# A change to a kernel

A Trainium2 kernel in raw Bass. Each change is traced through the code before it is run; then its result is given, and at the end why.

## The inputs

From the reference program:

~~~python
kernel_name = 'mk_early_fusion_d2_tok_img1024_r4_8a9f63'
~~~

The reference program's inputs, by name, type and shape:

~~~text
x: float32 [32, 3, 96, 96]
txt: float32 [32, 32, 256]
L0_tok_W: float32 [256, 768]
L0_tok_b: float32 [256]
L0_attn_Wq: float32 [256, 256]
L0_attn_bq: float32 [256]
L0_attn_Wk: float32 [256, 256]
L0_attn_bk: float32 [256]
L0_attn_Wv: float32 [256, 256]
L0_attn_bv: float32 [256]
L0_attn_Wo: float32 [256, 256]
L0_attn_bo: float32 [256]
L0_ffn_router_w: float32 [64, 256]
L0_ffn_e_bias: float32 [64]
L0_ffn_Wg: float32 [64, 256, 128]
L0_ffn_Wu: float32 [64, 256, 128]
L0_ffn_Wd: float32 [64, 128, 256]
L0_ffn_SWg: float32 [256, 256]
L0_ffn_SWu: float32 [256, 256]
L0_ffn_SWd: float32 [256, 256]
L1_attn_W_A: float32 [16, 256]
L1_attn_W_V: float32 [256, 256]
L1_attn_W_O: float32 [256, 256]
L1_attn_b_O: float32 [256]
L1_ffn_W1: float32 [8, 256, 1024]
L1_ffn_b1: float32 [8, 1024]
L1_ffn_W2: float32 [8, 1024, 256]
L1_ffn_b2: float32 [8, 256]
L1_ffn_Wr: float32 [256, 8]
L1_ffn_br: float32 [8]
~~~

## The kernel

This version passes the check below. Parts that the changes do not touch are left out, as marked.

~~~python
import concourse.bass as bass
from concourse import mybir
from contextlib import ExitStack
import numpy as np
P = 128
D = 256
DC = D // P
B = 32
NPATCH = 36
NTXT = 32
S = NPATCH + NTXT
T = B * S
# ... lines 13 to 15 left out
H = 16
HD = D // H
HC = H // DC
WINDOW = 64
NEG = -1e30
EPS = 1e-5
E0, K0, I0 = 64, 8, 128
G0, KG = 8, 4
SCALE0 = 2.5
# ... lines 25 to 30 stand in the diff
PAIRS = 2
SLOTS0 = FULL0 + PAIRS * ROUNDS0
assert FULL0 * P == T * K0 and 2 * (SLOTS0 - FULL0) >= E0
ORDER0 = [("full", 0), ("full", 1), ("pair", 0), ("full", 2), ("pair", 1),
          ("full", 3), ("full", 4), ("full", 5), ("full", 6), ("full", 7)]
# ... lines 36 to 43 left out
for pair in range(PAIRS1):
    ORDER1.insert(3 + 5 * pair, [(len(WHOLE1) + side, FULL1 + 2 * pair + side) for side in range(2)])
NDFT = 2 * S - 1
NF = S
TOK0 = T // 2
EBLK = 8
ABLK = 4
UNITS = ABLK * DC
# ... lines 52 to 64 left out
def constants():
    f = np.arange(NF)[None, :]
    j = np.arange(S)[:, None]
    turn = 2 * np.pi * (f * j % NDFT) / NDFT
    weight = np.where(np.arange(NF) == 0, 1.0, 2.0)[:, None] / NDFT
    q = np.arange(S)[:, None]
    k = np.arange(S)[None, :]
    p = np.arange(P)[:, None]
    g = np.arange(G0)
    parts_of = p + P * np.arange(2)[None, :]
    parts = {
        "ident": np.eye(P),
        "before": (p < np.arange(P)[None, :]) * 1.0,
        "iota": np.tile(np.arange(SLOTS0)[None, :], (P, 1)),
        "token": p + P * np.arange(NT)[None, :] - TOK0,
        "token_1": (lambda v: v + (v >= 0))(p + P * np.arange(NT)[None, :] - TOK0),
        "beyond": 4.0 * T + p,
        "slot_tile": p + P * np.arange(2)[None, :],
# ... lines 83 to 89 stand in the diff
        "part_half_1": np.where(p < FULL1, -1, p - FULL1),
        "fwd_re": np.cos(turn),
        "fwd_im": -np.sin(turn),
        "inv_re": (np.cos(turn).T * weight),
# ... lines 94 to 105 left out
def early_fusion(nc, a, out, upto=99):
    ctx = ExitStack()
    with ctx:
        k = {}
        def sb(name, shape, dt=fp32, stack=ctx):
            return stack.enter_context(nc.sbuf_tensor(name, shape, dt))
# ... lines 112 to 114 left out
        _, at = constants()
# ... lines 116 to 121 left out
        _, w2, b1, b2 = late_weights
# ... lines 123 to 128 left out
        def const(name, cols=None):
            c, r, n = at[name]
            return cst[0:r, c:c + (cols or n)]
        k["const"] = const
# ... lines 133 to 137 left out
        for n, stage in enumerate(stages):
# ... lines 139 to 150 left out
def embed_and_norm(nc, a, k):
# ... lines 152 to 155 left out
    BATCHES = list(zip([0] + ENDS[:-1], ENDS))
    with ExitStack() as st:
        sb = lambda n, s, d=fp32: k["sb"](n, s, d, st)
# ... lines 159 to 165 left out
        ps = st.enter_context(nc.psum_tensor("emb_ps", [P, 2, 512], fp32))
# ... lines 167 to 180 left out
        with nc.Block() as block:
            @block.sync
            def _(sp):
# ... lines 184 to 196 left out
                sp.dma_start(attn["bo"][:, :], a["bo"].broadcast_to([P, D])).then_inc(attn_in, 16)
            @block.scalar
            def _(act):
# ... lines 200 to 213 left out
                def root(i):
                    lo, hi = BATCHES[i]
                    act.wait_ge(measured, hi)
                    nc.scalar.activation(std[:, lo:hi], mv[:, lo:hi, 1], ACT.Sqrt, bias=eps[:, 0:1]).then_inc(rooted, 1)
# ... lines 218 to 281 left out
            def _(dve):
                for i in range(NB):
                    lo, hi = BATCHES[i]
                    for n in range(lo, hi + 2):
# ... lines 286 to 288 left out
                        if lo <= n - 1 < hi:
                            dve.wait_ge(placed, n)
                            nc.vector.bn_stats(stats[:, n - 1, :], h[:, n - 1, :]).then_inc(stated, 1)
                        if lo <= n - 2 < hi:
# ... lines 293 to 295 left out
                    nc.vector.reciprocal(rstd[:, lo:hi], std[:, lo:hi]).then_inc(inverted, 1)
                    dve.wait_ge(measured, hi)
                    dve.wait_ge(inverted, i + 1)
                    for t in range(lo, hi):
                        nc.vector.tensor_scalar(xn[:, t, :], h[:, t, :], mv[:, t, 0:1], rstd[:, t:t + 1],
                                                ALU.subtract, ALU.mult).then_inc(normed, 1)
def window_attention(nc, a, k, m, aT, wo):
    h, xT = k["h"], k["xT"]
    ident = k["const"]("ident")
    NBLK = B // ABLK
    CB = ABLK * S
    TILE = 2 * HD
    BANK = HC // 2 * TILE + HD
    def head_cols(c, m):
        bank = 2 * c + m // (HC // 2)
        first = bank * BANK - bank % 2 * HD + m % (HC // 2) * TILE
        return slice(first, first + TILE)
    with ExitStack() as st:
        sb = lambda n, s, d=fp32: k["sb"](f"wa_{n}", s, d, st)
        wq, wk, wv, bq, bk, bv, bo = (k["attn"][n] for n in ("wq", "wk", "wv", "bq", "bk", "bv", "bo"))
        w_in = k["attn_in"]
# ... lines 317 to 323 stand in the diff
        probsT = sb("probsT", [S, 2, HC, S])
        peak = sb("peak", [S, 2, HC])
# ... lines 326 to 332 stand in the diff
        (block_copied, keys_spread, vals_set, scored, masked, turned, weighted, jobs_done, jobs_moved, placed,
         peaked, shifted, exped, turn_moved, inverted, normalised, biased, ones_all) = sems(
            nc, k, "wa", "block_copied keys_spread vals_set scored masked turned weighted jobs_done "
            "jobs_moved placed peaked shifted exped turn_moved inverted normalised biased ones_all")
        def four(ap):
            return ap.rearrange("q (g m) n -> q g m n", g=2)
        JOBS = [("k1", 1), ("q1", 1), ("v", 0), ("v", 1), ("v", 2), ("v", 3), ("k0", 0), ("q0", 0)]
        first_jobs, mid_jobs = list(enumerate(JOBS)), list(enumerate(JOBS))
        last_jobs = list(enumerate(JOBS[:-2])) + [None, None]
        n_first, n_mid = len(JOBS), len(JOBS)
        PRO = 2
        def job_count(blk, n):
            return PRO + n if isinstance(blk, int) and blk == 0 else PRO + n_first + (blk - 1) * n_mid + n
        def blocks(eng, body):
            body(0, first_jobs)
            with eng.Fori(1, NBLK - 1, 1) as blk:
                body(blk, mid_jobs)
            body(NBLK - 1, last_jobs)
        with nc.Block() as block:
            @block.sync
            def _(sp):
                sp.dma_start(wo[:, :, :], a["wo"]).then_inc(m["routing_in"], 16)
                sp.dma_start(m["router"][:, :, :], a["router"]).then_inc(m["routing_in"], 16)
                sp.dma_start(m["e_bias"][:, :], a["e_bias"].broadcast_to([P, E0])).then_inc(m["routing_in"], 16)
                sp.dma_start(m["up"][:, :, :], a["shared_up"]).then_inc(m["routing_in"], 16)
                sp.dma_start(m["down"][:, :, :], a["shared_down"]).then_inc(m["routing_in"], 16)
# ... lines 359 to 365 stand in the diff
                    nc.gpsimd.tensor_tensor(probs[:, slot4, :, :], probs[:, slot4, :, :],
                                            peak[:, slot2, :].unsqueeze(2).broadcast_to([S, HC, S]),
                                            ALU.subtract).then_inc(shifted, 1)
                def body(blk, table):
                    for step in range(UNITS):
                        c, b = step // ABLK, step % ABLK
                        if c == 0:
                            if isinstance(blk, int) and blk == 0:
                                pool.wait_ge(jobs_moved, PRO)
                            else:
                                pool.wait_ge(jobs_moved, job_count(blk, 0))
                        else:
                            pool.wait_ge(jobs_moved, job_count(blk, JOBS.index(("k1", 1)) + 1))
                        if not (isinstance(blk, int) and blk == 0 and step < 2):
# ... lines 380 to 386 stand in the diff
                        if step == 6 and table is not last_jobs:
                            pool.wait_ge(jobs_done, job_count(blk, JOBS.index(("v", 3)) + 1))
                            nc.gpsimd.tensor_copy(xb[:, :, :], xT[:, :, bass.ds((blk + 1) * CB, CB)])\
                                .then_inc(block_copied, 1)
                blocks(pool, body)
                shift(NBLK * UNITS - 1, 3, 1)
            @block.tensor
            def _(pe):
# ... lines 395 to 403 left out
                def do_job(blk, n, job):
                    kind, which = job
                    pe.wait_ge(jobs_moved, job_count(blk, n))
                    if kind == "v":
                        if which == 0:
                            pe.wait_ge(block_copied, blk + 1)
# ... lines 410 to 413 left out
                    else:
                        ahead = 0 if which else 1
                        project(wq if kind[0] == "q" else wk, which,
                                lambda c: xT[:, c, bass.ds((blk + ahead) * CB, CB)])
                def turn(unit, slot4, slot2, first):
# ... lines 419 to 421 left out
                    for hd in range(HC):
                        mm = nc.tensor.transpose(pturn[0:S, hd // 4, (hd % 4) * S:(hd % 4 + 1) * S],
                                                 probs[:, slot4, hd, :], ident[0:S, 0:S])
                    mm.then_inc(turned, 1)
                def weigh(unit, slot2, img, c, first):
# ... lines 427 to 431 left out
                    for sums in range(2):
                        for hd in range(HC):
                            rows = slice(hd % (HC // 2) * TILE, (hd % (HC // 2) + 1) * TILE)
                            late = hd // (HC // 2)
                            of = ones[:, late * HD:late * HD + TILE] if sums else vals[:, img, head_cols(c, hd)]
# ... lines 437 to 439 left out
                def body(blk, table):
                    start = isinstance(blk, int) and blk == 0
                    for step in range(UNITS):
                        c, b = step // ABLK, step % ABLK
# ... lines 444 to 458 stand in the diff
                            do_job(blk, *table[step])
                        unit = blk * UNITS + step
                        if not (start and step < 2):
                            turn(unit - 2, (step - 2) % 4, step % 2, start and step == 2)
                        if not (start and step < 3):
                            v = (step - 3) % UNITS
                            weigh(unit - 3, (step - 3) % 2, v % ABLK, v // ABLK, start and step == 3)
                blocks(pe, body)
                n_units = NBLK * UNITS
                for step in range(3):
                    if step < 2:
                        turn(n_units + step - 2, (step - 2) % 4, step % 2, False)
                    v = (step - 3) % UNITS
                    weigh(n_units + step - 3, (step - 3) % 2, v % ABLK, v // ABLK, False)
            @block.vector
            def _(dve):
# ... lines 475 to 481 left out
                        dve.wait_ge(placed, unit - 1)
                    nc.vector.tensor_tensor(outs[:, slot, :], pout[:, 0:S], invsum[:, slot, :], ALU.mult)\
                        .then_inc(normalised, 1)
                def body(blk, table):
# ... lines 486 to 500 stand in the diff
                        if not (start and step < 3):
                            normalise(unit - 3, (step - 3) % 2, start and step < 5)
                        if start:
                            for t in range(2 * step, 2 * step + 2):
# ... lines 505 to 508 left out
                nc.vector.memset(ones[:, HD:2 * HD], 0.0).then_inc(vals_set, 1)
                blocks(dve, body)
                add_bias(NT - 1)
                for step in range(3):
                    normalise(NBLK * UNITS + step - 3, (step - 3) % 2)
            @block.scalar
            def _(act):
                scale = float(HD) ** -0.5
                def move_job(blk, n, job):
                    kind, which = job
                    act.wait_ge(jobs_done, job_count(blk, n + 1))
                    if kind == "v":
                        if isinstance(blk, int) and blk == 0 and which == 0:
                            act.wait_ge(vals_set, 1)
                        by_tile = vals[:, which, :].rearrange("s (b x) -> s b x", x=BANK)[:, :, 0:HC // 2 * TILE]\
                            .rearrange("s b (j y) -> s b j y", y=TILE)
                        nc.scalar.activation(by_tile[:, :, :, 0:HD],
                                             pjob[0:S, 0:D].rearrange("s (b j v) -> s b j v", b=2 * DC, v=HD),
                                             ACT.Copy).then_inc(jobs_moved, 1)
                    else:
                        dst, bias = (qT, bq) if kind[0] == "q" else (kT, bk)
                        nc.scalar.activation(dst[:, which, :], pjob[:, 0:CB], ACT.Identity,
                                             bias=bias[:, which:which + 1]).then_inc(jobs_moved, 1)
                def place_out(blk, step):
                    back = (step - 4) % UNITS
                    c, b = back // ABLK, back % ABLK
                    at_blk = blk if step >= 4 else blk - 1
                    act.wait_ge(normalised, blk * UNITS + step - 3)
                    nc.scalar.activation(aT[:, c, bass.ds(at_blk * CB + b * S, S)], outs[:, step % 2, :], ACT.Identity,
                                         bias=bv[:, c:c + 1]).then_inc(placed, 1)
                def exp(unit, slot):
                    act.wait_ge(shifted, unit + 1)
                    nc.scalar.activation(probs[:, slot, :, :], probs[:, slot, :, :], ACT.Exp, scale=scale)\
                        .then_inc(exped, 1)
                def move_turned(unit, slot):
                    act.wait_ge(turned, unit + 1)
                    nc.scalar.activation(four(probsT[:, slot, :, :]),
# ... lines 546 to 549 left out
                nc.scalar.activation(qT[:, 0, :], pjob[:, 0:CB], ACT.Identity, bias=bq[:, 0:1]).then_inc(jobs_moved, 1)
                act.wait_ge(jobs_done, 2)
                nc.scalar.activation(kT[:, 0, :], pjob[:, 0:CB], ACT.Identity, bias=bk[:, 0:1]).then_inc(jobs_moved, 1)
                def body(blk, table):
                    start = isinstance(blk, int) and blk == 0
                    for step in range(UNITS):
                        unit = blk * UNITS + step
                        if not (start and step < 1):
                            exp(unit - 1, (step - 1) % 4)
                        if table[step]:
                            move_job(blk, *table[step])
                        if not (start and step < 2):
                            move_turned(unit - 2, step % 2)
                        if not (start and step < 4):
                            place_out(blk, step)
                blocks(act, body)
                n_units = NBLK * UNITS
                for step in range(4):
                    place_out(NBLK, step)
                    if step < 1:
                        exp(n_units - 1, 3)
                    if step < 2:
                        move_turned(n_units + step - 2, step % 2)
def places(k, st, name, E, K, n_slots):
    sb = lambda n, s, d=fp32: k["sb"](f"{name}_{n}", s, d, st)
    return dict(
        E=E, K=K, n_slots=n_slots, token="token" if K == K0 else "token_1",
        chosen=sb("chosen", [P, NT, E]),
        chosen_b=sb("chosen_b", [P, NT, E], bf16),
        before_b=sb("before_b", [P, P], bf16),
# ... lines 580 to 630 left out
def part_experts_1(nc, k, link, r, counted):
# ... lines 632 to 638 left out
    full, half = r["full_below"][:, :], r["half_below"][:, :]
# ... lines 640 to 642 left out
def one_hots_1(nc, dve, k, r, link, hot):
    vt = nc.vector.tensor_tensor
    iota = r["iota_h"]
    for lo, hi in HOT_PARTS:
# ... lines 647 to 651 left out
        vt(r["hi_hot"][:, lo:hi, :], r["hi_is"][:, lo:hi, :], wide(r["token_h"], SLOTS1), ALU.mult).then_inc(hot, 1)
def gather_table_1(nc, pe, r, ptable, hot, tabled):
    for part, (lo, hi) in enumerate(HOT_PARTS):
# ... lines 655 to 695 left out
def part_experts(nc, k, link, r, counted):
# ... lines 697 to 705 left out
    full, half = r["full_below"][:, :], r["half_below"][:, :]
# ... lines 707 to 712 left out
        mm = nc.tensor.matmul(prow[:, q * P:(q + 1) * P], r["tile_expert"][:, q:q + 1], k["const"]("ident"),
                              start=True, stop=True)
# ... lines 715 to 723 left out
        sb = lambda n, s, d=fp32: k["sb"](f"m0_{n}", s, d, st)
# ... lines 725 to 745 left out
def join_and_route(nc, k, m, r, aT, wo):
# ... lines 747 to 751 left out
    BATCHES = [(0, 2), (2, 6), (6, 10), (10, 14), (14, NT)]
    batch_of = {t: n for n, (lo, hi) in enumerate(BATCHES) for t in range(lo, hi)}
    with ExitStack() as rs:
# ... lines 755 to 786 left out
        with nc.Block() as block:
# ... lines 788 to 794 left out
            def _(pool):
                nc.gpsimd.memset(eps[:, :], EPS).then_inc(eps_set, 1)
                nc.gpsimd.tensor_copy(r["before_b"][:, :], k["const"]("before")).then_inc(set_up, 1)
                nc.gpsimd.memset(r["ones_b"][:, :], 1.0).then_inc(set_up, 1)
                nc.gpsimd.tensor_copy(r["iota_h"][:, :], k["const"]("iota")).then_inc(set_up, 1)
                nc.gpsimd.tensor_copy(group_before_h[:, :], k["const"]("group_before")).then_inc(set_up, 1)
# ... lines 801 to 819 left out
            def _(act):
# ... lines 821 to 825 left out
                for n, (lo, hi) in enumerate(BATCHES):
                    act.wait_ge(measured, hi)
                    nc.scalar.activation(std[:, lo:hi], mv[:, lo:hi, 1], ACT.Sqrt, bias=eps[:, 0:1]).then_inc(rooted, 1)
# ... lines 829 to 888 left out
                        nc.tensor.matmul(pcount[:, t0 // 8, 0:n * E0], r["before_b"][:, :],
                                         chosen_b[:, t0:t0 + n, :].rearrange("p t e -> p (t e)"), start=True, stop=False)
# ... lines 891 to 936 left out
            def _(dve):
# ... lines 938 to 946 left out
                def normalise(n):
                    lo, hi = BATCHES[n]
                    dve.wait_ge(rooted, n + 1)
                    nc.vector.reciprocal(rstd[:, lo:hi], std[:, lo:hi]).then_inc(inverted, 1)
# ... lines 951 to 988 left out
                four = lambda x: x[:, :, :].rearrange("p t (g o) -> p t g o", g=G0)
# ... lines 990 to 1056 left out
def expert_tiles_0(nc, a, k, ids, tile_expert_row, x_rows, y_rows, r, coef, wt):
# ... lines 1058 to 1073 left out
    with ExitStack() as es:
        sb = lambda n, s, d=fp32: k["sb"](f"x0_{n}", s, d, es)
# ... lines 1076 to 1092 left out
        with nc.Block() as block:
# ... lines 1094 to 1100 left out
            def _(sp):
# ... lines 1102 to 1113 left out
                sp.dma_start(late["b_o"][:, :], a["b_o"].broadcast_to([P, D])).then_inc(late_in, 16)
                sp.dma_start(late["br"][:, :], a["br"].broadcast_to([P, E1])).then_inc(late_in, 16)
# ... lines 1116 to 1280 left out
def roll_layer(nc, a, k, r, wt, y_rows, shared_up, shared_down):
    h, xn, xT, late, logit1 = k["h"], k["xn"], k["xT"], k["late"], k["logit1"]
    x_rows = k["x_rows_1"]
    ident = k["const"]("ident")
    fwd = [k["const"]("fwd_re"), k["const"]("fwd_im")]
    inv = [k["const"]("inv_re"), k["const"]("inv_neg"), k["const"]("inv_im"), k["const"]("inv_im")]
    GI = 2
    NG = B // GI
    GC = GI * S
    YR = 4
    YH = K0 // 2
    def tiles_in(g):
        if not 0 <= g < NG:
            return []
        return [0, 1] if g == 0 else [g + 1]
    def tiles_out(g):
        if not 0 <= g < NG:
            return []
        return [g, g + 1] if g == NG - 1 else [g]
    STEPS = NG + 3
    turns, batches = [], []
    for i in range(STEPS):
        for kind, ts in (("in", tiles_in(i - 1)), ("out", tiles_out(i - 3))):
# ... lines 1304 to 1306 left out
    turn_at = {key: n for n, key in enumerate(turns)}
    batch_at = {key: n for n, key in enumerate(batches)}
    with ExitStack() as st:
        sb = lambda n, s, d=fp32: k["sb"](f"rl_{n}", s, d, st)
        idx = sb("idx", [P, NT * K0], u32)
        y = sb("y", [P, YR, K0, D])
# ... lines 1313 to 1315 left out
        z = sb("z", [H, GI, S])
        zpeak, zsum = sb("zpeak", [H, GI]), sb("zsum", [H, GI])
        zt = sb("zt", [S, GI, H])
        zf = sb("zf", [NF, 2, 2, GI, H])
        v = sb("v", [S, 2, GI, D])
        term = sb("term", [NF, 2, 4, GI * D])
        aT = xT
        x4 = sb("x4", [P, 3, D])
        pz = st.enter_context(nc.psum_tensor("rl_pz", [P, 512], fp32))
        po = st.enter_context(nc.psum_tensor("rl_po", [P, 512], fp32))
        pt = st.enter_context(nc.psum_tensor("rl_pt", [P, 512], fp32))
        pr = st.enter_context(nc.psum_tensor("rl_pr", [P, 2, D], fp32))
        pv = st.enter_context(nc.psum_tensor("rl_pv", [P, 2, D], fp32))
        pf = st.enter_context(nc.psum_tensor("rl_pf", [P, 3, 512], fp32))
        plog = po[:, DC * GC:DC * GC + NT * E1]
        (indexed, set_up, added, in_measured, out_measured, logged, rooted, scaled, normed, turned, turn_moved, z_done, z_moved,
         z_shifted, exped, z_normed, z_turned, zt_moved, zf_done, zf_moved, v_done, v_moved, forwarded, terms,
         inverted, out_moved, projected, proj_added, logits, rows_out, chain) = sems(
            nc, k, "rl", "indexed set_up added in_measured out_measured logged rooted scaled normed turned turn_moved z_done "
            "z_moved z_shifted exped z_normed z_turned zt_moved zf_done zf_moved v_done v_moved forwarded terms "
            "inverted out_moved projected proj_added logits rows_out chain")
# ... lines 1337 to 1342 stand in the diff
        weights_in, = sems(nc, k, "rl", "weights_in")
        w1, w2, _, _ = k["late_weights"]
        with nc.Block() as block:
            @block.sync
            def _(sp):
                for g in range(NG):
                    if g == NG - 8:
                        for s, e in enumerate(GUESSED[0:2]):
# ... lines 1351 to 1359 left out
            def _(pool):
# ... lines 1361 to 1363 left out
                for t in range(NT):
                    if t >= YR:
                        pool.wait_ge(added, (t - YR + 1) * K0)
                    for kk in range(K0):
                        n = t * K0 + kk
                        nc.gpsimd.indirect_dma_start(y[:, t % YR, kk, :], None, y_rows,
                                                     bass.IndirectOffsetOnAxis(ap=idx[:, n:n + 1], axis=0))\
                            .then_inc(y_in[t % YR * 2 + kk // YH], 16)
            @block.tensor
            def _(pe):
# ... lines 1374 to 1381 left out
                def mix_logits(g):
                    pe.wait_ge(turn_moved, turn_at["in", tiles_in(g)[-1]] + 1)
# ... lines 1384 to 1389 left out
                def values(g):
                    if g:
                        pe.wait_ge(v_moved, g)
                    for b in range(GI):
                        n = g * GI + b
                        for c in range(DC):
                            mm = nc.tensor.matmul(pv[0:S, b, :], xT[:, c, n * S:(n + 1) * S], late["w_v"][:, c, :],
                                                  start=(c == 0), stop=(c == DC - 1))
                    mm.then_inc(v_done, 1)
                def forward(g, part):
                    n = g * 2 + part
                    pe.wait_ge(v_moved, g + 1)
                    if n >= 3:
                        pe.wait_ge(terms, 2 * (n - 2))
                    nc.tensor.matmul(pf[0:NF, n % 3, :], fwd[part], v[:, g % 2, :, :].rearrange("s b n -> s (b n)"),
                                     start=True, stop=True).then_inc(forwarded, 1)
                def turn_mix(g):
                    pe.wait_ge(z_normed, g + 1)
                    for b in range(GI):
                        mm = nc.tensor.transpose(pz[0:S, b * H:(b + 1) * H], z[:, b, :], ident[0:H, 0:H])
                    mm.then_inc(z_turned, 1)
                def forward_mix(g):
                    pe.wait_ge(zt_moved, g + 1)
                    for part in range(2):
                        mm = nc.tensor.matmul(pz[0:NF, (1 + part) * GI * H:(2 + part) * GI * H], fwd[part],
# ... lines 1415 to 1438 stand in the diff
                    mm.then_inc(projected, 1)
                filler = r["chosen_b"][:, :, :].rearrange("p t e -> p (t e)")[:, 0:512]
                def fill_mix(g, n):
                    pe.wait_ge(z_moved, g + 1)
                    for _ in range(n):
# ... lines 1444 to 1449 stand in the diff
                def choose(t):
                    pe.wait_ge(turn_moved, turn_at["out", t] + 1)
                    for c in range(DC):
                        mm = nc.tensor.matmul(plog[:, t * E1:(t + 1) * E1], x4[:, t % 3, c * P:(c + 1) * P],
# ... lines 1454 to 1464 left out
                def shared_second(n):
                    pe.wait_ge(sh_hid, n + 1)
                    if n >= 2:
                        pe.wait_ge(sh_added, n - 1)
# ... lines 1469 to 1472 left out
                for n in range(LATE + 2):
                    if n < LATE:
# ... lines 1475 to 1477 left out
                pe.wait_ge(sh_added, LATE)
                for i in range(STEPS):
                    g1, g2, g3 = i - 1, i - 2, i - 3
                    has1, has2 = 0 <= g1 < NG, 0 <= g2 < NG
                    outs = tiles_out(g3)
# ... lines 1483 to 1488 stand in the diff
                        mix_logits(g1)
                        values(g1)
                    if has2:
                        invert(g2)
                    for t in outs:
                        turn("out", t)
                    if has1:
                        fill_mix(g1, 2)
# ... lines 1497 to 1502 stand in the diff
                        turn_mix(g1)
                        fill_values(g1, 1)
                        forward_mix(g1)
            @block.scalar
            def _(act):
                def move_out(g):
                    act.wait_ge(inverted, g + 1)
                    nc.scalar.activation(aT[:, :, g * GC:(g + 1) * GC], po[:, 0:DC * GC].rearrange("p (c n) -> p c n", c=DC),
                                         ACT.Copy).then_inc(out_moved, 1)
                def move_mix(g):
# ... lines 1513 to 1515 left out
                    nc.scalar.activation(z[:, :, :].rearrange("m b s -> m (b s)"), pz[0:H, 0:GC], ACT.Copy,
                                         scale=float(HD) ** -0.5).then_inc(z_moved, 1)
                def move_values(g):
# ... lines 1519 to 1521 left out
                    nc.scalar.activation(v[:, g % 2, :, :], pv[0:S, :, :], ACT.Copy).then_inc(v_moved, 1)
                def root(kind, ts):
# ... lines 1524 to 1528 left out
                    nc.scalar.activation(rstd[:, which, a:z], std[:, which, a:z], ACT.Exp, scale=-0.5).then_inc(rooted, 1)
                def normalise(kind, ts):
                    which = int(kind == "out")
                    act.wait_ge(scaled, batch_at[kind, ts[0]] + 1)
                    for t in ts:
                        nc.scalar.activation(xn[:, t, :], h[:, t, :], ACT.Identity, bias=shift[:, which, t:t + 1],
                                             scale=rstd[:, which, t:t + 1]).then_inc(normed, 1)
# ... lines 1536 to 1544 left out
                def exp(g):
                    act.wait_ge(z_shifted, g + 1)
                    nc.scalar.activation(z[:, :, :], z[:, :, :], ACT.Exp).then_inc(exped, 1)
                def move_mix_turned(g):
                    act.wait_ge(z_turned, g + 1)
                    nc.scalar.activation(zt[:, :, :].rearrange("s b m -> s (b m)"), pz[0:S, 0:GI * H], ACT.Copy)\
                        .then_inc(zt_moved, 1)
                def move_mix_forwarded(g):
                    act.wait_ge(zf_done, g + 1)
                    if g >= 2:
                        act.wait_ge(terms, (g - 1) * 4)
                    nc.scalar.activation(zf[:, g % 2, :, :, :].rearrange("f r b m -> f (r b m)"), pz[0:NF, GI * H:3 * GI * H],
                                         ACT.Copy).then_inc(zf_moved, 1)
                for n in range(LATE):
# ... lines 1559 to 1566 left out
                for i in range(STEPS):
                    g1, g2, g3 = i - 1, i - 2, i - 3
                    has1, has2 = 0 <= g1 < NG, 0 <= g2 < NG
                    ins, outs = tiles_in(g1), tiles_out(g3)
# ... lines 1571 to 1576 left out
                        root("out", outs)
                    if has1:
                        move_mix(g1)
                    if outs:
# ... lines 1581 to 1592 stand in the diff
            def _(dve):
                done = [0]
                def link(ins):
                    done[0] += 1
                    ins.then_inc(chain, 1)
                    dve.wait_ge(chain, done[0])
                def combine(t, first, last):
                    for kk in range(first, last):
                        if kk % YH == 0:
                            dve.wait_ge(y_in[t % YR * 2 + kk // YH], (t // YR + 1) * YH * 16)
                        if kk:
                            dve.wait_ge(added, t * K0 + kk)
                        nc.vector.scalar_tensor_tensor(h[:, t, :], y[:, t % YR, kk, :], wt[:, t, kk:kk + 1], h[:, t, :],
                                                       ALU.mult, ALU.add).then_inc(added, 1)
                def measure_in(t):
                    dve.wait_ge(added, (t + 1) * K0)
                    measure("in", t)
# ... lines 1610 to 1614 left out
                def scale(kind, ts):
                    which, a, z = int(kind == "out"), ts[0], ts[-1] + 1
                    dve.wait_ge(rooted, batch_at[kind, a] + 1)
                    dve.wait_ge(out_measured if which else in_measured, z)
                    nc.vector.scalar_tensor_tensor(shift[:, which, a:z], mv[:, which, a:z, 0], -1.0, rstd[:, which, a:z],
                                                   ALU.mult, ALU.mult).then_inc(scaled, 1)
                def mix_shift(g):
                    dve.wait_ge(z_moved, g + 1)
                    link(nc.vector.tensor_reduce(zpeak[:, :], z[:, :, :], AX.X, ALU.max))
                    nc.vector.tensor_tensor(z[:, :, :], z[:, :, :], zpeak[:, :].unsqueeze(2).broadcast_to([H, GI, S]),
                                            ALU.subtract).then_inc(z_shifted, 1)
                def mix_norm(g):
# ... lines 1627 to 1629 left out
                    nc.vector.tensor_tensor(z[:, :, :], z[:, :, :], zsum[:, :].unsqueeze(2).broadcast_to([H, GI, S]),
# ... lines 1631 to 1637 left out
                def multiply(g):
# ... lines 1639 to 1642 left out
                    for i, part, zpart in ((0, 0, 0), (2, 0, 1), (1, 1, 1), (3, 1, 0)):
# ... lines 1644 to 1646 left out
                        nc.vector.tensor_tensor(term[:, s, i, :].rearrange("f (m n) -> f m n", n=HD),
                                                pf[0:NF, n % 3, :].rearrange("f (m n) -> f m n", n=HD),
                                                weights.unsqueeze(2).broadcast_to([NF, GI * H, HD]), ALU.mult)\
                            .then_inc(terms, 1)
# ... lines 1651 to 1655 left out
                def shared_add(n):
                    t = SHARED[n]
                    dve.wait_ge(sh_down, n + 1)
                    nc.vector.tensor_tensor(h[:, t, :], h[:, t, :], sh_pdown[n % 2], ALU.add).then_inc(sh_added, 1)
                for n in range(LATE + 2):
                    if n < LATE:
# ... lines 1662 to 1684 stand in the diff
                        scale("out", outs)
                    for t in now:
                        combine(t, 0, YH)
                    if has1:
                        mix_shift(g1)
                    for t in now:
                        combine(t, YH, YH + 2)
                    if has1:
                        mix_norm(g1)
                    for t in now:
                        combine(t, YH + 2, K0)
                        measure_in(t)
                dve.wait_ge(logits, NT)
                link(nc.vector.tensor_tensor(logit1[:, :, :], plog.rearrange("p (t e) -> p t e", e=E1),
                                             late["br"][:, :].unsqueeze(1).broadcast_to([P, NT, E1]), ALU.add))
def mixture_1(nc, a, k):
    h = k["h"]
    with ExitStack() as st:
        sb = lambda n, s, d=fp32: k["sb"](f"m1_{n}", s, d, st)
# ... lines 1704 to 1731 left out
        with ExitStack() as rs:
# ... lines 1733 to 1738 left out
            prank = rs.enter_context(nc.psum_tensor("m1_prank", [P, 512], fp32))[:, 0:NT * E1]
            ptotal = rs.enter_context(nc.psum_tensor("m1_ptotal", [P, 512], fp32))[:, 0:NT * E1]
            ptable = rs.enter_context(nc.psum_tensor("m1_ptable", [P, 512], fp32))
            prow = rs.enter_context(nc.psum_tensor("m1_prow", [1, 512], fp32))
# ... lines 1743 to 1745 left out
            with nc.Block() as block:
# ... lines 1747 to 1752 left out
                def _(pool):
                    nc.gpsimd.memset(r["ones_b"][:, :], 1.0).then_inc(set_up, 1)
                    nc.gpsimd.tensor_scalar(r["rank_b"][:, :], k["const"]("before"), 1.0, None, ALU.subtract)\
# ... lines 1756 to 1760 left out
                    nc.gpsimd.tensor_copy(r["iota_h"][:, :], k["const"]("iota")[:, 0:P]).then_inc(set_up, 1)
                    nc.gpsimd.tensor_copy(r["token_h"][:, :], k["const"]("token_1")).then_inc(set_up, 1)
# ... lines 1763 to 1810 left out
                    link(nc.vector.tensor_scalar(unused[:, :], ptable[:, 0:SLOTS1], 0.0, k["const"]("beyond")[:, 0:1],
                                                 ALU.is_equal, ALU.mult))
# ... lines 1813 to 1818 left out
def expert_tiles_1(nc, a, k, r, ids, ids_out, tile_expert_row, x_rows, w1, w2, guessed_in, gate_out):
# ... lines 1820 to 1832 left out
    with ExitStack() as es:
        sb = lambda n, s, d=fp32: k["sb"](f"x1_{n}", s, d, es)
# ... lines 1835 to 1850 left out
        with nc.Block() as block:
# ... lines 1852 to 1922 left out
            def _(pe):
# ... lines 1924 to 1931 left out
                def up(j):
# ... lines 1933 to 1937 left out
                    for half in range(FC1 // HB):
                        if j >= R:
                            pe.wait_ge(hid_ready, (j - R) * 2 + half + 1)
# ... lines 1941 to 2056 left out
~~~

## The check

Each version is built for the chip and then run in the instruction-level simulator with its race detector on. The run must end, and the outputs must be finite and agree with the reference within bounds. A version can fail by a data race, a semaphore race, a deadlock, NaN or inf, wrong values, a read of memory that it has not written, or a refusal by the build. The simulator fills memory that was never written with NaN and refuses most reads of bytes that still belong to an earlier tile.

## Change 1, to the kernel above

~~~diff
--- before.py
+++ after.py
@@ -25,6 +25,8 @@
 REPLACED = -3e38
 E1, F1 = 8, 1024
 FC1 = F1 // P
+STRIP = 2 * HD
+STRIPS, PER = P // STRIP, STRIP // HD
 HALF = P // 2
 LANES, ROUNDS0 = 8, T * K0 // P // 8
 FULL0 = LANES * ROUNDS0
@@ -83,7 +85,7 @@
         "part_slot": np.where(parts_of < FULL0, parts_of, FULL0 + (parts_of - FULL0) // 2),
         "part_half": np.where(parts_of < FULL0, -1, parts_of - FULL0),
         "group_before": np.tile((g[None, :] < g[:, None]).reshape(1, -1) * 1.0, (P, 1)),
-        "head_of": (p % (P // 2) // HD == np.arange(HC // 2)[None, :]) * 1.0,
+        "head_of": (p % STRIP // HD == np.arange(PER)[None, :]) * 1.0,
         "down_from": np.tile(E1 - np.arange(E1)[None, :], (P, 1)),
         "mask": np.where((k <= q) & (q - k < WINDOW), 0.0, NEG),
         "part_slot_1": np.where(p < FULL1, p, FULL1 + (p - FULL1) // 2),
@@ -317,7 +319,7 @@
         xb = sb("xb", [P, DC, CB])
         qT = sb("qT", [P, DC, CB])
         kT = sb("kT", [P, DC, CB])
-        kheads = sb("kheads", [P, 2, HC // 2, S])
+        kheads = sb("kheads", [P, 2, PER, S])
         vals = sb("vals", [S, ABLK, 2 * DC * BANK])
         ones = sb("ones", [S, 3 * HD])
         probs = sb("probs", [S, 4, HC, S])
@@ -326,7 +328,7 @@
         invsum = sb("invsum", [P, 2, S])
         outs = sb("outs", [P, 2, S])
         s_attn = st
-        pscore = s_attn.enter_context(nc.psum_tensor("wa_scores", [P, 2, 2, 512], fp32))
+        pscore = s_attn.enter_context(nc.psum_tensor("wa_scores", [P, STRIPS, 512], fp32))
         pturn = s_attn.enter_context(nc.psum_tensor("wa_turn", [P, 2, 512], fp32))
         pout = s_attn.enter_context(nc.psum_tensor("wa_out", [P, 512], fp32))
         pjob = s_attn.enter_context(nc.psum_tensor("wa_job", [P, 512], fp32))
@@ -359,7 +361,7 @@
             @block.gpsimd
             def _(pool):
                 nc.gpsimd.tensor_copy(xb[:, :, :], xT[:, :, 0:CB]).then_inc(block_copied, 1)
-                head_of = k["const"]("head_of").unsqueeze(2).broadcast_to([P, HC // 2, S])
+                head_of = k["const"]("head_of").unsqueeze(2).broadcast_to([P, PER, S])
                 pool.wait_ge(w_in, 112)
                 def shift(unit, slot4, slot2):
                     pool.wait_ge(peaked, unit + 1)
@@ -380,7 +382,7 @@
                             pool.wait_ge(scored, blk * UNITS + step - 1)
                         nc.gpsimd.tensor_tensor(
                             kheads[:, step % 2, :, :],
-                            kT[:, c, b * S:(b + 1) * S].unsqueeze(1).broadcast_to([P, HC // 2, S]),
+                            kT[:, c, b * S:(b + 1) * S].unsqueeze(1).broadcast_to([P, PER, S]),
                             head_of, ALU.mult).then_inc(keys_spread, 1)
                         if not (isinstance(blk, int) and blk == 0 and step == 0):
                             shift(blk * UNITS + step - 1, (step - 1) % 4, (step - 1) % 2)
@@ -444,15 +446,14 @@
                         if step == 0:
                             pe.wait_ge(jobs_moved, job_count(blk, 0))
                         pe.wait_ge(keys_spread, blk * UNITS + step + 1)
-                        if not (start and step < 2):
-                            pe.wait_ge(masked, blk * UNITS + step - 1)
+                        if not (start and step < 1):
+                            pe.wait_ge(masked, blk * UNITS + step)
                         if step == 4:
                             pe.wait_ge(jobs_moved, job_count(blk, JOBS.index(("q1", 1)) + 1))
-                        for quarter in range(4):
-                            m, g = quarter // 2 * 2, quarter % 2
-                            half = slice(g * P // 2, (g + 1) * P // 2)
-                            mm = nc.tensor.matmul(pscore[0:S, step % 2, g, m * S:(m + 2) * S], qT[half, c, b * S:(b + 1) * S],
-                                                  kheads[half, step % 2, m:m + 2, :].rearrange("p m n -> p (m n)"),
+                        for g in range(STRIPS):
+                            strip = slice(g * STRIP, (g + 1) * STRIP)
+                            mm = nc.tensor.matmul(pscore[0:S, g, 0:PER * S], qT[strip, c, b * S:(b + 1) * S],
+                                                  kheads[strip, step % 2, :, :].rearrange("p m n -> p (m n)"),
                                                   start=True, stop=True)
                         mm.then_inc(scored, 1)
                         if table[step]:
@@ -486,15 +487,15 @@
                     start = isinstance(blk, int) and blk == 0
                     for step in range(UNITS):
                         unit = blk * UNITS + step
-                        scores = pscore[0:S, step % 2, :, 0:4 * S].rearrange("q g (m n) -> q g m n", n=S)
+                        scores = pscore[0:S, :, 0:PER * S].rearrange("q g (m n) -> q g m n", n=S)
                         dve.wait_ge(scored, unit + 1)
                         if not (start and step < 4):
                             dve.wait_ge(turned, unit - 3)
                         if not (start and step < 2):
                             dve.wait_ge(shifted, unit - 1)
-                        nc.vector.tensor_tensor(four(probs[:, step % 4, :, :]), scores,
+                        nc.vector.tensor_tensor(probs[:, step % 4, :, :].rearrange("q (g m) n -> q g m n", m=PER), scores,
                                                 k["const"]("mask").unsqueeze(1).unsqueeze(1)
-                                                .broadcast_to([S, 2, HC // 2, S]), ALU.add).then_inc(masked, 1)
+                                                .broadcast_to([S, STRIPS, PER, S]), ALU.add).then_inc(masked, 1)
                         dve.wait_ge(masked, unit + 1)
                         nc.vector.tensor_reduce(peak[:, step % 2, :], probs[:, step % 4, :, :], AX.X, ALU.max)\
                             .then_inc(peaked, 1)
@@ -1337,6 +1338,7 @@
         sh_up, sh_gated, sh_hid, sh_down, sh_added = sems(nc, k, "rl", "sh_up sh_gated sh_hid sh_down sh_added")
         SHARED = list(range(SHARED_EARLY, NT))
         LATE = len(SHARED)
+        EARLY_SUMS = {5: (0, 0, YH), 7: (0, YH, K0), 9: (1, 0, YH), 10: (1, YH, K0)}
         sh_gate, sh_hidden = x4[:, 0, :], x4[:, 1:3, :]
         sh_pdown = [pr[:, 0, :], pv[:, 0, :]]
         y_in = ring_sems(nc, k, "rl_y_in", 2 * YR)
@@ -1415,24 +1417,27 @@
                                               zt[:, :, :].rearrange("s b m -> s (b m)"), start=True, stop=True)
                     mm.then_inc(zf_done, 1)
                 def invert(g):
-                    pe.wait_ge(terms, (g + 1) * 4)
                     if g:
                         pe.wait_ge(out_moved, g)
-                    for c in range(DC):
-                        for b in range(GI):
-                            for i in range(4):
-                                for half in range(2):
-                                    lo = b * D + c * P + half * (P // 2)
-                                    mm = nc.tensor.matmul(
-                                        po[half * (P // 2):(half + 1) * (P // 2), (c * GI + b) * S:(c * GI + b + 1) * S],
-                                        term[:, g % 2, i, lo:lo + P // 2], inv[i], start=(i == 0), stop=(i == 3))
+                    for n, pair in enumerate(((0, 2), (1, 3))):
+                        pe.wait_ge(terms, g * 4 + (n + 1) * 2)
+                        for c in range(DC):
+                            for b in range(GI):
+                                for i in pair:
+                                    for half in range(2):
+                                        lo = b * D + c * P + half * (P // 2)
+                                        mm = nc.tensor.matmul(
+                                            po[half * (P // 2):(half + 1) * (P // 2),
+                                               (c * GI + b) * S:(c * GI + b + 1) * S],
+                                            term[:, g % 2, i, lo:lo + P // 2], inv[i], start=(i == 0), stop=(i == 3))
                     mm.then_inc(inverted, 1)
                 def project(g):
-                    pe.wait_ge(out_moved, g + 1)
                     if g:
                         pe.wait_ge(proj_added, g)
                     for s, t in enumerate(tiles_out(g)):
                         nc.tensor.matmul(pr[:, s, :], ident, late["b_o"][:, :], start=True, stop=False)
+                        if not s:
+                            pe.wait_ge(out_moved, g + 1)
                         for c in range(DC):
                             mm = nc.tensor.matmul(pr[:, s, :], aT[:, c, t * P:(t + 1) * P], late["w_o"][:, c, :],
                                                   start=False, stop=(c == DC - 1))
@@ -1444,6 +1449,11 @@
                         nc.tensor.matmul(pz[:, :], r["before_b"][:, :], filler, start=True, stop=True)
                 def fill_values(g, n):
                     pe.wait_ge(v_moved, g + 1)
+                    for _ in range(n):
+                        nc.tensor.matmul(pv[:, :, :].rearrange("p b n -> p (b n)"), r["before_b"][:, :], filler,
+                                         start=True, stop=True)
+                def fill_end(n):
+                    pe.wait_ge(v_moved, NG)
                     for _ in range(n):
                         nc.tensor.matmul(pv[:, :, :].rearrange("p b n -> p (b n)"), r["before_b"][:, :], filler,
                                          start=True, stop=True)
@@ -1483,6 +1493,8 @@
                     if has2:
                         forward(g2, 0)
                         forward(g2, 1)
+                    if not has1:
+                        fill_end(8)
                     for t in tiles_in(g1):
                         turn("in", t)
                     if has1:
@@ -1497,6 +1509,8 @@
                         fill_values(g1, 2)
                     if has2:
                         project(g2)
+                        if not has1:
+                            fill_end(8)
                     for t in outs:
                         choose(t)
                     if has1:
@@ -1581,12 +1595,13 @@
                         normalise("out", outs)
                     if has1:
                         move_values(g1)
+                    if has1:
+                        exp(g1)
                     if has2:
                         move_out(g2)
                     for t in outs:
                         move_turned("out", t)
                     if has1:
-                        exp(g1)
                         move_mix_turned(g1)
                         move_mix_forwarded(g1)
             @block.vector
@@ -1662,23 +1677,23 @@
                         shared_hidden(n)
                     if n >= 2:
                         shared_add(n - 2)
-                    if n in (7, 8):
-                        combine(0, (n - 7) * 3, (n - 7) * 3 + 3)
-                dve.wait_ge(sh_added, LATE)
-                combine(0, 6, K0)
-                measure_in(0)
+                    if n in EARLY_SUMS:
+                        combine(*EARLY_SUMS[n])
+                    if n == 8:
+                        measure_in(0)
+                measure_in(1)
                 for i in range(STEPS):
                     g1, g2, g3 = i - 1, i - 2, i - 3
                     has1, has2 = 0 <= g1 < NG, 0 <= g2 < NG
                     outs = tiles_out(g3)
-                    now = tiles_in(i)[-1:]
+                    now = tiles_in(i) if i else []
                     if outs:
                         add_projected(g3)
-                    if has1:
-                        scale("in", tiles_in(g1))
                     for t in outs:
                         dve.wait_ge(proj_added, g3 + 1)
                         measure("out", t)
+                    if has1:
+                        scale("in", tiles_in(g1))
                     if has2:
                         multiply(g2)
                     if outs:
~~~

### Trace

1. The hunks in order:
   - Constants: `STRIP`=32, `STRIPS`=4, `PER`=2.
   - `head_of` goes from 4 columns to 2.
   - `kheads` becomes [128,2,2,68].
   - `pscore` becomes [128,4,512], four banks with no step slot.
   - Pool broadcasts follow `PER`.
   - The PE score loop has four 32-row matmuls, and its `masked` wait is one unit tighter.
   - The DVE mask view is [68,4,2,68].
   - `EARLY_SUMS` is added.
   - `invert` is split into term pairs (0,2) and (1,3) in `po`.
   - `project` waits on `out_moved` after its bias matmul.
   - `fill_end` is new; it writes `pv` and waits on `v_moved`.
   - Two `fill_end(8)` calls appear in the PE loop.
   - ACT `exp` moves ahead of `move_out`.
   - The DVE early combines are rescheduled, `wait_ge(sh_added, LATE)` is removed, `now` changes, and `scale("in")` moves after the out measure.

2. Score shapes. HD=16, HC=8, S=68. Head hd occupies rows 16·hd, so its strip is hd//2 and its place in the strip is hd%2. The mask writes `probs` as "(g m)" with m=2, giving 2g+m = hd, the old order. Each output is `pscore[0:S, g, 0:136]`, 544 bytes in bank g. The row tiles start at 0, 32, 64 and 96, which the Trainium skill (TensorE) lists as tile positions. Unordered writes from different row tiles of one tiling mode may not share a bank and 32-partition quadrant; here strip g always goes to bank g. PSUM is 4+2+1+1 = 8 banks, as before. The DVE add has one PSUM input. The shapes close.

3. Is the single score buffer safe? At unit u, PE runs `pe.wait_ge(masked, blk * UNITS + step)`, so masks 0..u-1 are complete before the banks are rewritten. At u=1 it waits for 1, and at u=9 (block 1, step 1) for 9. Could it lock? Mask u-1 needs `scored` u, which PE has issued. It also needs `turned` u-4, whose last turn (unit u-5) is issued in PE step u-3, and `shifted` u-2, from Pool step u-2. None of these needs score u. `kheads` keeps two slots, and Pool waits `scored` ≥ u-1 before reuse. Attention closes.

4. Early sums. `added` counts 8 per tile, tile 0 then tile 1, and `measure_in(0)` at n=8 follows the sums at n=5 and 7. Keys 9 and 10 need LATE ≥ 9, but `SHARED_EARLY` stands in a left-out line, so this stays undecided. After the loop, `now` at i=1 is [2], at i=15 [16], at i≥16 empty. With tiles 0 and 1 taken early, all 17 tiles are covered once.

5. Does removing `dve.wait_ge(sh_added, LATE)` leave a DVE read-after-write on `h`? `combine(2, 0, YH)` at i=1 precedes `mix_shift(0)`. That call waits `z_moved`, which ACT raises after moving the mix logits that PE issues after its own `pe.wait_ge(sh_added, LATE)`; the wait lines inside `move_mix` are left out. Later tiles would be ordered through that chain. Tile 2 matters only if it is among `SHARED`, which is unseen. No fault is shown.

6. `invert`, with real regions. `po` is one bank; block (c,b) takes columns (2c+b)·68 onward. Pass n=0 runs (0,0) with i=0 `start=True` then i=2, then (0,1) with i=0 `start=True`, and so on. The Trainium skill (PSUM) states that a `first_mm` matmul clears the written-bits of the whole 2 KiB bank over the quadrants it writes. Half 0 writes quadrants 0 and 1, half 1 quadrants 2 and 3, for every (c,b). So the start at (0,1) clears the bits of (0,0), and by the end of pass 0 only (1,1) still has bits set. Pass n=1 then issues i=1 with `start=False` on (0,0): its bit is clear, so it overwrites the sum of terms 0 and 2. The same befalls (0,1) and (1,0). Before the change all four terms of a block ran before the next block's start. This is a finding: three of four blocks keep only terms 1 and 3. The values are finite and wrong, provided the run reaches `invert`.

7. Does `project` close? For s=0 it issues the `b_o` matmul into `pr` after `proj_added` ≥ g, then waits `out_moved` before reading `aT`. For s=1 the wait has already passed. The groups run one after the other. This closes.

8. PE loop, first trip. STEPS = NG+3 = 19 with NG = 32/2 = 16. At i=0, `g1, g2, g3 = i - 1, i - 2, i - 3` gives -1, -2, -3, so `has1` and `has2` are both False. The new lines are `if not has1:` and `fill_end(8)`, at the level of `if has2:`. Is the guard meant only for i=17 and 18? It is equally true at i=0. `fill_end` begins with `pe.wait_ge(v_moved, NG)`, that is `v_moved` ≥ 16, before PE has run `values` once.

9. Can `v_moved` reach 16 without PE? Its increment is `.then_inc(v_moved, 1)` in ACT's `move_values(g1)`, called once per g1. Its wait lines are left out, so assume the most generous case, where it never waits on PE. ACT's trip i=1 still calls `move_mix_turned(0)`, which runs `act.wait_ge(z_turned, g + 1)`. `z_turned` is raised only by PE's `turn_mix(0)`, which sits in PE trip i=1. ACT therefore cannot pass its trip i=1, and `v_moved` is at most 1. PE waits for 16 at i=0 and never reaches i=1. The cycle holds on every schedule.

10. Could PE skip that line? The loop is a Python `range(STEPS)` starting at 0, and the printed lines from `for i in range(STEPS):` through `outs = tiles_out(g3)` run directly into the hunk. No `if i` encloses the call. The second call, under `if has2`, is confined to i=17, when `has1` is False and g2=15; all 16 values can have moved by then, so that call alone is harmless.

11. Remaining reorders. ACT `exp(g1)` before `move_out(g2)` needs `z_shifted` from `mix_shift(g1)`. The printed DVE work before it (add_projected for g3, multiply, scale, the first combines) asks for nothing from `move_out(g2)`. `scale("in")` after the out measure adds only waits that DVE supplies itself, such as the `proj_added` wait. Neither adds a cycle.

12. Ranking. The hang is met first: PE stops at i=0 of the roll layer, before any `invert` runs, so the lost partial sums of step 6 are never reached. The LATE question of step 4 would also give a hang. The forecast is a deadlock, with PE waiting on `v_moved` ≥ 16 and ACT waiting on PE.

Verdict before the run: it deadlocks (chance of passing: 2 in 100).

### Result

The version deadlocked.

~~~text
DeadlockException: Deadlock detected!
simulate(): machine quiescent with 38 timeline(s) still parked — deadlock:
  core 0 I-10882: parked on SemWait { wait: SyncWait { sync_type: semaphore, id: 108, ant_name: Some("rl_normed"), wait_mode: sem_ge_imm, wait_value: Some(5), wait_reg: None }, receive_overhead_ns: 0 }
  core 0 I-11091: parked on SemWait { wait: SyncWait { sync_type: semaphore, id: 102, ant_name: Some("rl_added"), wait_mode: sem_ge_imm, wait_value: Some(24), wait_reg: None }, receive_overhead_ns: 8 }
  core 0 I-11480: parked on SemWait { wait: SyncWait { sync_type: semaphore, id: 121, ant_name: Some("rl_v_moved"), wait_mode: sem_ge_imm, wait_value: Some(16), wait_reg: None }, receive_overhead_ns: 29 }
  core 0 I-12839: parked on SemWait { wait: SyncWait { sync_type: semaphore, id: 109, ant_name: Some("rl_turned"), wait_mode: sem_ge_imm, wait_value: Some(1), wait_reg: None }, receive_overhead_ns: 8 }
[cut]
~~~

## Trying a fix

Steps 8 and 9: I-11480, parked on `rl_v_moved` ≥ 16, is PE's first `fill_end(8)` at i=0; `rl_turned` ≥ 1 is a wait left unserved behind it. The guard must admit only i above NG. Step 6's masked fault, repeated `start=True` in `po`, is mended too.

~~~diff
--- before.py
+++ after.py
@@ -1430,5 +1430,5 @@
                                             po[half * (P // 2):(half + 1) * (P // 2),
                                                (c * GI + b) * S:(c * GI + b + 1) * S],
-                                            term[:, g % 2, i, lo:lo + P // 2], inv[i], start=(i == 0), stop=(i == 3))
+                                            term[:, g % 2, i, lo:lo + P // 2], inv[i], start=(c == b == i == 0), stop=(i == 3))
                     mm.then_inc(inverted, 1)
                 def project(g):
@@ -1494,5 +1494,5 @@
                         forward(g2, 0)
                         forward(g2, 1)
-                    if not has1:
+                    if g1 >= NG:
                         fill_end(8)
                     for t in tiles_in(g1):
~~~

The first `fill_end` now runs only at i=17 and 18, after all 16 `values` groups were issued. In `invert`, each half starts once per group, at block (0,0). The other blocks find cleared bits, overwrite with term 0, then add terms 2, 1 and 3 on disjoint columns. `plog` shares the bank, but `choose` never runs inside `invert`. A race on `h`, or one in left-out lines of the roll layer, could still show; a pass is likelier. Chance of passing: 77 in 100.

The patched version stopped with an error in the simulator.

~~~text
RuntimeError: I-11546: start=False matmul into rl_po outside an open accumulation group in that PSUM bank (none started, already stopped, or the data belongs to another group): missing start=True?
~~~

### A second try, on top of the first

The first fault is gone: PE passes i=0 and reaches matmuls into `rl_po`. There the second mend fell short. I-11546 is a `start=False` matmul that the simulator finds outside an open group. With `start=(c == b == i == 0)`, blocks (0,1), (1,0) and (1,1) start no group of their own, while block (0,0) issues `stop=(i == 3)` early in pass n=1, before their terms 1 and 3. The message does not say which block it refused; a stopped group is likely. A repair has to start, fill and stop each block before the next one starts, so no start clears bits still needed. Moving the pair loop inside `c` and `b` does that. Block (0,0) still begins after two terms, and `start=(i == 0)` returns.

~~~diff
--- before.py
+++ after.py
@@ -1420,8 +1420,8 @@
                     if g:
                         pe.wait_ge(out_moved, g)
-                    for n, pair in enumerate(((0, 2), (1, 3))):
-                        pe.wait_ge(terms, g * 4 + (n + 1) * 2)
-                        for c in range(DC):
-                            for b in range(GI):
+                    for c in range(DC):
+                        for b in range(GI):
+                            for n, pair in enumerate(((0, 2), (1, 3))):
+                                pe.wait_ge(terms, g * 4 + (n + 1) * 2)
                                 for i in pair:
                                     for half in range(2):
@@ -1430,5 +1430,5 @@
                                             po[half * (P // 2):(half + 1) * (P // 2),
                                                (c * GI + b) * S:(c * GI + b + 1) * S],
-                                            term[:, g % 2, i, lo:lo + P // 2], inv[i], start=(c == b == i == 0), stop=(i == 3))
+                                            term[:, g % 2, i, lo:lo + P // 2], inv[i], start=(i == 0), stop=(i == 3))
                     mm.then_inc(inverted, 1)
                 def project(g):
~~~

Each block of `po` now runs terms 0, 2, 1, 3 in one group per half, as the kernel before the change did with 0 to 3, and the halves lie in different quadrants. The repeated waits ask for nothing beyond `terms` ≥ 4g+4, which the old `invert` also needed. No space changes. What remains is a fault later in the roll layer: a race on `h` after the early sums, or `fill_end` at the end. That weighs little. Chance of passing: 88 in 100.

The patched version passed the check.

The pass confirms both mends together; neither was tested alone, and the patched version was not run on a chip. It cures, but orders more than needed: only block (0,0) starts before terms 1 and 3, so most of the pair overlap is given up. "A repair has to start, fill and stop each block" is too strong: one start per half with `stop` held to the last block also keeps the bits.

## Why change 1 failed

A wait is sound only if what it counts can be raised before it. PE's new wait at i=0 asks for `v_moved` ≥ 16, while ACT cannot raise it past 1 until PE has run its trip i=1. Before the change no `fill_end` stood in PE's loop.

`invert` had a separate fault. By the PSUM page that step 6 cites, a `first_mm` clears the written-bits of its whole bank over the quadrants it writes, so a block's later terms must not follow another block's start there. Before the change, all four terms of a block ran together.

The simulator adds a rule about flags: as its message puts it, a `start=False` matmul outside an open accumulation group in that PSUM bank is refused here. The first try kept the sums right by the bit rule, since the same page says that `last_mm` has no observable effect on the hardware; block by block, both rules hold.

A chip would hang on the first fault too: the Trainium skill (debugging hangs) lists an unsatisfiable set of semaphore waits as a cause.

The trace in hindsight. Steps 8 to 10 decided it, and hold. Step 12's "The LATE question of step 4 would also give a hang" holds as a conditional: an `EARLY_SUMS` key of LATE+2 or more would skip a sum, and `measure_in(1)` would wait for an `added` of 16 that DVE never raises. The patched version keeps that table and passes, so the doubt closes. No run showed step 6's wrong values: the first try changed its start flags before `invert` was reached, and met a refusal over the group instead. Step 6's "The values are finite and wrong" follows from the chip's bit rule; the simulator might have refused the matmul first, since its message lists data that belongs to another group. Steps 5 and 9 leaned on left-out wait lines, step 9 safely, by granting the most generous case.

To carry over. When a guard such as `not has1` is meant for the last trips of a software pipeline, evaluate it at the first trip too, where the stage index is negative, and compare any wait it admits with what has been produced by then. When accumulation groups in one bank are interleaved, recheck both the start and the stop flags.
